# Layer-normalised online-gradient recurrence gated by a top-6 mixture of experts

A Trainium2 kernel in Tile, and a series of changes to it. Each change is traced through the code, then its result is given.

The kernel walks 64 tiles of 16 time steps by 8 batch rows, so that each tile fills 128 partitions. For groups of one, two or four tiles, `project`, `gates` and `solve_0` to `solve_6` build the gates and the inverse of a block-triangular system. `errors_1`, `errors_2` and `update` then carry the recurrent weight through the PSUM tile `wt_ps`, and `experts` and `finish` form the output. Matrix products run on the PE, most of them with operands split into high and low parts, while Vector, Scalar and GpSimd share the elementwise work. The table `events` fixes the order in which the steps are written, eight spots per tile, and PE and SP keep that order; other order comes from tracked dependencies and tile slots.

## The reference

~~~python
import numpy as np
import jax
import jax.numpy as jnp
def _softmax(x, axis=-1):
    return jax.nn.softmax(x, axis=axis)
def _gelu(x):
    return jax.nn.gelu(x, approximate=True)
def _silu(x):
    return jax.nn.silu(x)
def _sigmoid(x):
    return jax.nn.sigmoid(x)
def _layernorm(x, axis=-1, eps=1e-05):
    m = jnp.mean(x, axis=axis, keepdims=True)
    v = jnp.var(x, axis=axis, keepdims=True)
    return (x - m) / jnp.sqrt(v + eps)
def _scatter_add(tgt, idx, src, axis=0):
    return tgt.at[idx].add(src)
def _segment_sum(src, seg, n):
    return jax.ops.segment_sum(src, seg, n)
kernel_name = 'mk_recurrent_d1_jaxref_r4_e6d03b'
def setup_inputs(seed: int=0):
    np.random.seed(seed)
    _w = jnp.asarray
    def _L0_attn_setup():
        import jax, jax.numpy as jnp
        import numpy as np
        B, S, D = (8, 512, 256)
        key = jax.random.key(seed)
        k1, k2, k3, k4 = jax.random.split(key, 4)
        x = jax.random.normal(k1, (B, S, D), dtype=jnp.float32)
        W0 = jax.random.normal(k2, (D, D), dtype=jnp.float32) / jnp.sqrt(jnp.float32(D))
        Wkv = jax.random.normal(k3, (2 * D, D), dtype=jnp.float32) / jnp.sqrt(jnp.float32(D))
        bkv = jax.random.normal(k4, (2 * D,), dtype=jnp.float32) * 0.01
        eta = jnp.float32(0.1)
        return {'x': x, 'W0': W0, 'Wkv': Wkv, 'bkv': bkv, 'eta': eta}
    _L0_attn_in = _L0_attn_setup()
    def _L0_ffn_setup():
        import jax, jax.numpy as jnp
        import numpy as np
        HIDDEN = 256
        NUM_EXPERTS = 16
        TOP_K = 6
        EPS = 1e-10
        key = jax.random.key(seed)
        k1, k2, k3, k4 = jax.random.split(key, 4)
        tokens = jax.random.normal(k1, (4, 512, HIDDEN), dtype=jnp.float32)
        bound = 1.0 / np.sqrt(HIDDEN)
        router_w = jax.random.uniform(k2, (NUM_EXPERTS, HIDDEN), jnp.float32, -bound, bound)
        router_b = jax.random.uniform(k3, (NUM_EXPERTS,), jnp.float32, -bound, bound)
        expert_w = jax.random.normal(k4, (NUM_EXPERTS, HIDDEN, HIDDEN), dtype=jnp.float32) / np.sqrt(HIDDEN)
        return {'tokens': tokens, 'router_w': router_w, 'router_b': router_b, 'expert_w': expert_w}
    _L0_ffn_in = _L0_ffn_setup()
    _d = {'L0_attn_x': _L0_attn_in['x'], 'L0_attn_W0': _L0_attn_in['W0'], 'L0_attn_Wkv': _L0_attn_in['Wkv'], 'L0_attn_bkv': _L0_attn_in['bkv'], 'L0_attn_eta': _L0_attn_in['eta'], 'L0_ffn_router_w': _L0_ffn_in['router_w'], 'L0_ffn_router_b': _L0_ffn_in['router_b'], 'L0_ffn_expert_w': _L0_ffn_in['expert_w']}
    _x0 = _d['L0_attn_x']
    _d['L0_attn_x'] = jax.random.normal(jax.random.fold_in(jax.random.key(seed), 1), (8, 1024, 256), dtype=_x0.dtype)
    del _x0
    return _d
def reference(L0_attn_x, L0_attn_W0, L0_attn_Wkv, L0_attn_bkv, L0_attn_eta, L0_ffn_router_w, L0_ffn_router_b, L0_ffn_expert_w):
    def _L0_attn_ref(x, W0, Wkv, bkv, eta):
        import jax, jax.numpy as jnp
        import numpy as np
        B, S, D = (8, 512, 256)
        b, s, d = x.shape
        v = jnp.einsum('bsd,ed->bse', x, Wkv[d:, :]) + bkv[d:]
        scale = 2.0 / (b * d)
        def step(W, inp):
            xt, vt = inp
            y = xt @ W.T
            err = y - vt
            gW = scale * (err.T @ xt)
            return (W - eta * gW, y)
        xs = jnp.swapaxes(x, 0, 1)
        vs = jnp.swapaxes(v, 0, 1)
        _, ys = jax.lax.scan(step, W0, (xs, vs))
        return jnp.swapaxes(ys, 0, 1)
    def _L0_ffn_ref(tokens, router_w, router_b, expert_w):
        import jax, jax.numpy as jnp
        import numpy as np
        HIDDEN = 256
        NUM_EXPERTS = 16
        TOP_K = 6
        EPS = 1e-10
        B, S, H = tokens.shape
        E = expert_w.shape[0]
        T = B * S
        logits = jnp.einsum('bsh,eh->bse', tokens, router_w) + router_b
        probs = jax.nn.softmax(logits, axis=-1)
        top_p, top_i = jax.lax.top_k(probs, TOP_K)
        top_p = top_p / (jnp.sum(top_p, axis=-1, keepdims=True) + EPS)
        x = tokens.reshape(T, H)
        flat_i = top_i.reshape(T, TOP_K)
        flat_p = top_p.reshape(T, TOP_K)
        gate = jnp.zeros((T, E), dtype=flat_p.dtype)
        gate = gate.at[jnp.arange(T)[:, None], flat_i].add(flat_p)
        acc = jnp.maximum(jnp.sum(gate, axis=-1), EPS)
        out = jnp.zeros_like(x)
        for e in range(E):
            out = out + x @ expert_w[e] * gate[:, e:e + 1]
        out = (out / acc[:, None]).reshape(B, S, H)
        out = out + EPS * jnp.sum(top_p, axis=-1, keepdims=True)
        return out
    x = L0_attn_x
    xn = _layernorm(x, axis=-1)
    s = _L0_attn_ref(xn, L0_attn_W0, L0_attn_Wkv, L0_attn_bkv, L0_attn_eta)
    g = _silu(_L0_ffn_ref(xn, L0_ffn_router_w, L0_ffn_router_b, L0_ffn_expert_w))
    x = x + s * g
    return x
_drawn_inputs = setup_inputs
def setup_inputs(seed=0):
    import zlib
    import numpy as np
    out = dict(_drawn_inputs(seed))
    spreads = {}
    factors = {'L0_attn_bkv': 200.0}
    for name, (base, spread) in spreads.items():
        noise = np.random.default_rng([zlib.crc32(name.encode()), seed]).standard_normal(out[name].shape)
        drawn = base * np.exp(spread * noise) if base else spread * noise
        out[name] = jnp.asarray(drawn.astype(out[name].dtype))
    for name, factor in factors.items():
        out[name] = (out[name] * factor).astype(out[name].dtype)
    return out
~~~

## The kernel

This version passes the check below.

~~~python
from contextlib import ExitStack
import concourse.bass as bass
import concourse.tile as tile
from concourse import mybir
from concourse.masks import make_identity
from concourse._compat import with_exitstack
F32 = mybir.dt.float32
F32R = mybir.dt.float32r
AF = mybir.ActivationFunctionType
ALU = mybir.AluOpType
AX = mybir.AxisListType
PSUM = bass.MemoryType.PSUM
P = 128
Q = 32
TOP_K = 6
LN_EPS = 1e-5
EPS = 1e-10
ABSENT = -3.0e38
TAKEN = 3.0e38
GROUP = 4
AHEAD = 5
BY_PE = 4
ON_ACT = (1, 3, 5, 7, 9, 11)
@with_exitstack
def ttt_moe_kernel(
    ctx: ExitStack,
    tc: tile.TileContext,
    x: bass.AP,
    w0: bass.AP,
    wkv: bass.AP,
    bkv: bass.AP,
    eta: bass.AP,
    router_w: bass.AP,
    router_b: bass.AP,
    expert_w: bass.AP,
    out: bass.AP,
):
    nc = tc.nc
    B, S, D = x.shape
    NE = router_w.shape[0]
    KD = D // P
    TS = P // B
    NT = S // TS
    NPAIR = NE // 2
    NVR = D + NE
    NQ = P // Q
    assert D == 2 * P and TS * B == P and NT * TS == S and B == 8 and TS == 16
    const = ctx.enter_context(tc.tile_pool(name="const", bufs=1))
    state = ctx.enter_context(tc.tile_pool(name="state", bufs=2))
    xin = ctx.enter_context(tc.tile_pool(name="xin", bufs=10))
    prep = ctx.enter_context(tc.tile_pool(name="prep", bufs=AHEAD + 1))
    group = ctx.enter_context(tc.tile_pool(name="group", bufs=2))
    work = ctx.enter_context(tc.tile_pool(name="work", bufs=2))
    small = ctx.enter_context(tc.tile_pool(name="small", bufs=4))
    dram = ctx.enter_context(tc.tile_pool(name="dram", bufs=3, space=bass.MemoryType.DRAM))
    ps_misc = ctx.enter_context(tc.tile_pool(name="ps_misc", bufs=2, space=PSUM))
    ps_solve = ctx.enter_context(tc.tile_pool(name="ps_solve", bufs=1, space=PSUM))
    ps_exp = ctx.enter_context(tc.tile_pool(name="ps_exp", bufs=3, space=PSUM))
    ps_rec = ctx.enter_context(tc.tile_pool(name="ps_rec", bufs=1, space=PSUM))
    counts = [1, 1, 2]
    while sum(counts) < NT:
        counts.append(min(GROUP, NT - sum(counts)))
    where = []
    for n, c in enumerate(counts):
        where += [(n, sum(counts[:n]), j) for j in range(c)]
    x_tiles = {}
    def load(i):
        if i % 2 == 0:
            x_tiles[i // 2] = xin.tile([P, KD, D], F32, tag="in", name=f"x_{i // 2}")
        nc.sync.dma_start(
            out=x_tiles[i // 2][:, i % 2, :],
            in_=x[:, i * TS : (i + 1) * TS, :].rearrange("b t d -> t b d"),
        )
    def x_tile(i):
        return x_tiles[i // 2][:, i % 2, :]
    def solving(name):
        return ps_solve.tile([P, 512], F32, tag="solve", name=name)
    def misc(name):
        return ps_misc.tile([P, 512], F32, tag="misc", name=name)
    raws = {}
    def fetch_expert(e):
        raws[e] = xin.tile([P, KD, D], F32, tag="in", name=f"raw_{e}")
        nc.sync.dma_start(out=raws[e], in_=expert_w[e].rearrange("(k p) f -> p k f", p=P))
    load(0)
    r_raw = const.tile([NE, D], F32)
    nc.sync.dma_start(out=r_raw, in_=router_w)
    w_raw = const.tile([P, 2 * KD, D], F32)
    nc.sync.dma_start(out=w_raw[:, KD:, :], in_=wkv[D:, :].rearrange("(c p) d -> p c d", p=P))
    fetch_expert(0)
    fetch_expert(1)
    bias = const.tile([P, NVR], F32)
    nc.sync.dma_start(out=bias[:, D:], in_=router_b.partition_broadcast(P))
    eta_sb = const.tile([P, 1], F32)
    nc.sync.dma_start(out=eta_sb, in_=eta.partition_broadcast(P))
    fetch_expert(2)
    fetch_expert(3)
    nc.sync.dma_start(out=bias[:, :D], in_=bkv[D:].partition_broadcast(P))
    ident = const.tile([P, P], F32)
    make_identity(nc, ident)
    neg_half = const.tile([P, 1], F32)
    nc.gpsimd.memset(neg_half, -0.5)
    def split(hi, lo, src, engine=None):
        nc.scalar.copy(hi, src)
        (engine or nc.vector).tensor_sub(lo, src, hi.bitcast(F32))
    w_vr = [const.tile([P, KD, NVR], F32R, tag=f"w_vr{n}", name=f"w_vr{n}") for n in range(2)]
    def transpose_w():
        for k in range(KD):
            t = misc(f"wtr_{k}")
            for c in range(KD):
                nc.tensor.transpose(
                    t[:, c * P : (c + 1) * P], w_raw[:, KD + c, k * P : (k + 1) * P], ident
                )
            nc.tensor.transpose(t[:, D : D + NE], r_raw[:, k * P : (k + 1) * P], ident[:NE, :NE])
            split(w_vr[0][:, k, :], w_vr[1][:, k, :], t[:, :NVR])
    wt_ps = ps_rec.tile([P, KD * D], F32, tag="wt_ps", name="wt_ps")
    def new_state(i):
        hi = state.tile([P, KD, D], F32R, tag="wt_hi", name=f"wt_hi_{i}")
        lo = state.tile([P, KD, D], F32R, tag="wt_lo", name=f"wt_lo_{i}")
        split(hi.rearrange("p k e -> p (k e)"), lo.rearrange("p k e -> p (k e)"), wt_ps)
        return hi, lo
    def first_state():
        for n in range(2 * KD):
            k, c = n // KD, n % KD
            nc.tensor.matmul(
                wt_ps[:, k * D + c * P : k * D + (c + 1) * P],
                lhsT=w_raw[:, c, k * P : (k + 1) * P], rhs=ident,
                start=(n == 0), stop=True, skip_group_check=True,
            )
        return new_state(0)
    we = [const.tile([P, KD, NE, D], F32R, tag=f"we{n}", name=f"we{n}") for n in range(2)]
    def split_experts(pair):
        for e in (2 * pair, 2 * pair + 1):
            split(we[0][:, :, e, :], we[1][:, :, e, :], raws.pop(e), nc.gpsimd if e % 2 else nc.vector)
    def at(b, size=Q):
        return slice(b * size, (b + 1) * size)
    class Prepared:
        pass
    tiles = {}
    def layernorm(i):
        q = tiles[i] = Prepared()
        xt = x_tile(i)
        st = small.tile([P, nc.vector.BN_STATS_DIM], F32, tag="st", name=f"st_{i}")
        nc.vector.bn_stats(st, xt)
        mv = small.tile([P, nc.vector.BN_AGGR_DIM], F32, tag="mv", name=f"mv_{i}")
        nc.vector.bn_aggr(mv, st)
        ve = small.tile([P, 1], F32, tag="ve", name=f"ve_{i}")
        nc.gpsimd.tensor_scalar_add(ve, mv[:, 1:2], LN_EPS)
        rstd = small.tile([P, 1], F32, tag="rstd", name=f"rstd_{i}")
        nc.gpsimd.tensor_tensor(rstd, ve, neg_half, ALU.pow)
        q.xn = work.tile([P, D], F32, tag="xn", name=f"xn_{i}", bufs=3)
        nc.vector.tensor_scalar(q.xn, xt, mv[:, 0:1], rstd, ALU.subtract, ALU.mult)
        if i < BY_PE:
            return
        q.xT = work.tile([P, KD * P], F32, tag="xT", name=f"xT_{i}", bufs=3)
        xr = work.tile([P, D], F32, tag="xr", name=f"xr_{i}")
        nc.vector.transpose(
            xr.rearrange("p (c k t) -> p k c t", c=NQ, k=KD),
            q.xn.rearrange("p (k c t) -> p k c t", c=NQ, k=KD),
        )
        bounce = dram.tile([NQ, Q, NQ, KD * Q], F32, tag="bounce", name=f"bounce_{i}")
        nc.sync.dma_start(out=bounce.rearrange("b d c f -> (b d) (c f)"), in_=xr)
        for c in range(NQ):
            nc.sync.dma_start(
                out=q.xT[at(c), :].rearrange("p (b f) -> p b f", b=NQ),
                in_=bounce[:, :, c, :].rearrange("b d f -> d b f"),
            )
    def transpose_x(i):
        q = tiles[i]
        q.xT_two = prep.tile([P, KD, 2, P], F32R, tag="xT_two", name=f"xT_two_{i}")
        q.xT_hi, q.xT_lo = q.xT_two[:, :, 0, :], q.xT_two[:, :, 1, :]
        if i < BY_PE:
            t = misc(f"xtr_{i}")
            for k in range(KD):
                nc.tensor.transpose(t[:, k * P : (k + 1) * P], q.xn[:, k * P : (k + 1) * P], ident)
            split(q.xT_hi, q.xT_lo, t[:, : KD * P].rearrange("p (k t) -> p k t", k=KD))
        else:
            hi, lo = (a.rearrange("p k (b t) -> p k b t", b=NQ) for a in (q.xT_hi, q.xT_lo))
            split(hi, lo, q.xT.rearrange("p (b k t) -> p k b t", b=NQ, k=KD))
        q.xn_hi = prep.tile([P, D], F32R, tag="xn_hi", name=f"xn_hi_{i}")
        q.xn_lo = prep.tile([P, D], F32R, tag="xn_lo", name=f"xn_lo_{i}")
        split(q.xn_hi, q.xn_lo, q.xn, nc.gpsimd)
    def accumulate(o, hi, lo, rhs_hi, rhs_lo, first=True, **kw):
        terms = [t for a, b, r in zip(hi, lo, rhs_hi) for t in ((a, r), (b, r))]
        terms += zip(hi, rhs_lo)
        for m, (a, b) in enumerate(terms):
            nc.tensor.matmul(
                o, lhsT=a, rhs=b, start=first and m == 0, stop=(m == len(terms) - 1), **kw
            )
    def project(i, g, j):
        q = tiles[i]
        gram = misc(f"gram_{i}")
        for k in range(KD):
            nc.tensor.matmul(
                gram[:, : 2 * P], lhsT=q.xT_hi[:, k, :],
                rhs=q.xT_two[:, k, :, :].rearrange("p n t -> p (n t)"),
                start=(k == 0), stop=(k == KD - 1), skip_group_check=True,
            )
        q.gram, q.cross = gram, work.tile([P, P], F32R, tag="cross", name=f"cross_{i}")
        nc.scalar.copy(q.cross, gram[:, P : 2 * P])
        vr = misc(f"vr_{i}")
        accumulate(
            vr[:, :NVR],
            [q.xT_hi[:, k, :] for k in range(KD)], [q.xT_lo[:, k, :] for k in range(KD)],
            [w_vr[0][:, k, :] for k in range(KD)], [w_vr[1][:, k, :] for k in range(KD)],
        )
        nc.vector.tensor_add(g.lg[:, j, :NE], vr[:, D:NVR], bias[:, D:])
        q.vr = vr
    def project_end(i, g, j):
        q = tiles[i]
        nc.tensor.matmul(
            q.gram[:, :P], lhsT=q.cross, rhs=ident_r, start=False, stop=True, skip_group_check=True
        )
        q.hv = prep.tile([P, D], F32, tag="hv", name=f"hv_{i}")
        nc.vector.scalar_tensor_tensor(
            q.hv, q.vr[:, :D], -0.5, half_b, op0=ALU.mult, op1=ALU.subtract
        )
        xx = work.tile([P, P], F32, tag="xx", name=f"xx_{i}")
        nc.vector.tensor_add(xx, q.gram[:, :P], q.cross.bitcast(F32))
        nc.vector.tensor_mul(g.a[:, j, :, :], xx.unsqueeze(1).broadcast_to([P, 2, P]), masks)
    layernorm(0)
    transpose_w()
    ident_r = const.tile([P, P], F32R)
    nc.scalar.copy(ident_r, ident)
    ident_q = const.tile([P, Q], F32)
    for b in range(NQ):
        nc.scalar.copy(ident_q[at(b), :], ident[at(b), at(b)])
    neg_c = const.tile([P, 1], F32)
    nc.vector.tensor_scalar_mul(neg_c, eta_sb, -2.0 / (B * D))
    half_b = const.tile([P, D], F32)
    nc.gpsimd.tensor_scalar_mul(half_b, bias[:, :D], 0.5)
    ones = const.tile([P, P], F32)
    nc.gpsimd.memset(ones, 1.0)
    keep = const.tile([P, 2, P], F32)
    nc.gpsimd.affine_select(
        out=keep[:, 0, :], in_=ones, compare_op=ALU.is_ge, fill=0.0, base=-B,
        pattern=[[-B, TS], [0, B]], channel_multiplier=1,
    )
    nc.gpsimd.affine_select(
        out=keep[:, 1, :], in_=ones, compare_op=ALU.is_gt, fill=0.0, base=0,
        pattern=[[B, TS], [0, B]], channel_multiplier=-1,
    )
    masks = const.tile([P, 2, P], F32)
    nc.vector.tensor_scalar_mul(masks, keep, neg_c)
    u_full, t_half = [], []
    for n in range(2):
        u = const.tile([P, GROUP, P], F32, tag=f"u_{n}", name=f"u_{n}")
        nc.gpsimd.memset(u, 0.0)
        u_full.append(u)
        t = const.tile([P // 2, GROUP, P // 2], F32, tag=f"t_{n}", name=f"t_{n}")
        nc.gpsimd.memset(t, 0.0)
        t_half.append(t)
    stores = {}
    def open_group(n, first, count):
        m, j = first // GROUP, first % GROUP
        if j == 0:
            store = stores[m] = Prepared()
            store.a = group.tile([P, GROUP, 2, P], F32, tag="a", name=f"a_{m}")
            store.lg = group.tile([P, GROUP, NE + 2], F32, tag="lg", name=f"lg_{m}")
            nc.gpsimd.memset(store.lg[:, :, NE:], ABSENT)
            store.u, store.t = u_full[m % 2], t_half[m % 2]
            store.u_hi = group.tile([P, GROUP, P], F32R, tag="u_hi", name=f"u_hi_{m}")
            store.u_lo = group.tile([P, GROUP, P], F32R, tag="u_lo", name=f"u_lo_{m}")
            for name in ("q1", "q2", "uq", "tq", "z"):
                setattr(store, name, group.tile([P, GROUP, Q], F32, tag=name, name=f"{name}_{m}", bufs=1))
            store.z2 = group.tile([P // 2, GROUP, P // 2], F32, tag="z2", name=f"z2_{m}", bufs=1)
        g = Prepared()
        g.n, g.first, g.count = n, first, count
        for name, t in vars(stores[m]).items():
            setattr(g, name, t[:, j : j + count])
        return g
    def gates(g):
        n, c = g.n, g.count
        def wide(name, w=NE, bufs=2):
            return group.tile([P, GROUP, w], F32, tag=name, name=f"{name}_{n}", bufs=bufs)[:, :c, :]
        def narrow(name):
            return group.tile([P, GROUP], F32, tag=name, name=f"{name}_{n}", bufs=4)[:, :c]
        lg, top, d, ex = g.lg, wide("top", 8), wide("d"), wide("ex")
        marked, chosen, gate = wide("marked", NE + 2), wide("chosen"), wide("gate", bufs=4)
        for j in range(c):
            nc.vector.max(top[:, j, :], lg[:, j, :NE])
        nc.vector.tensor_sub(d, lg[:, :, :NE], top[:, :, 0:1].broadcast_to([P, c, NE]))
        nc.vector.memset(top[:, :, TOP_K:], ABSENT)
        nc.scalar.activation(ex, d, AF.Exp)
        for j in range(c):
            nc.vector.match_replace(
                marked[:, j, :], in_to_replace=top[:, j, :], in_values=lg[:, j, :], imm_value=TAKEN
            )
        s_all, s_top, den, r_den = narrow("s_all"), narrow("s_top"), narrow("den"), narrow("r_den")
        total, acc, eps_sum = narrow("total"), narrow("acc"), narrow("eps_sum")
        nc.vector.tensor_reduce(s_all, ex, AX.X, ALU.add)
        nc.vector.scalar_tensor_tensor(
            chosen, marked[:, :, :NE], TAKEN, ex, op0=ALU.is_equal, op1=ALU.mult
        )
        nc.vector.tensor_reduce(s_top, chosen, AX.X, ALU.add)
        nc.vector.scalar_tensor_tensor(den, s_all, EPS, s_top, op0=ALU.mult, op1=ALU.add)
        nc.vector.reciprocal(r_den, den)
        nc.vector.tensor_mul(total, s_top, r_den)
        nc.vector.scalar_tensor_tensor(acc, total, EPS, den, op0=ALU.max, op1=ALU.mult)
        nc.vector.reciprocal(acc, acc)
        nc.vector.tensor_mul(gate, chosen, acc.unsqueeze(2).broadcast_to([P, c, NE]))
        nc.vector.tensor_scalar_mul(eps_sum, total, EPS)
        for j in range(c):
            q = tiles[g.first + j]
            q.gate, q.eps_sum = gate[:, j, :], eps_sum[:, j : j + 1]
            q.u_hi, q.u_lo = g.u_hi[:, j, :], g.u_lo[:, j, :]
    def step_q(g, name, rhs, out):
        c = g.count
        ps = solving(f"{name}_ps_{g.n}")
        for j in range(c):
            for b in range(P // Q):
                nc.tensor.matmul(
                    ps[at(b), j * Q : (j + 1) * Q], lhsT=g.a[at(b), j, 0, at(b)],
                    rhs=rhs[at(b), j, :], start=True, stop=True, skip_group_check=True,
                )
        nc.vector.tensor_add(
            out, ps[:, : c * Q].rearrange("p (j q) -> p j q", q=Q),
            ident_q.unsqueeze(1).broadcast_to([P, c, Q]),
        )
    def solve_0(g):
        c = g.count
        for b in range(P // Q):
            nc.vector.tensor_add(
                g.q1[at(b)], g.a[at(b), :, 1, at(b)],
                ident_q[at(b), :].unsqueeze(1).broadcast_to([Q, c, Q]),
            )
    def solve_1(g):
        step_q(g, "q2", g.q1, g.q2)
    def solve_2(g):
        c = g.count
        step_q(g, "uq", g.q2, g.uq)
        nc.vector.transpose(
            g.tq.rearrange("p j q -> p (j q)"), g.uq.rearrange("p j q -> p (j q)")
        )
        for b in range(P // Q):
            nc.gpsimd.tensor_copy(g.u[at(b), :, at(b)], g.uq[at(b)])
        for b in range(2):
            nc.gpsimd.tensor_copy(g.t[at(b), :, at(b)], g.tq[at(b)])
    def solve_3(g):
        c = g.count
        ps = solving(f"z_ps_{g.n}")
        for j in range(c):
            o = slice(j * Q, (j + 1) * Q)
            for a, b in ((0, 1), (2, 3)):
                nc.tensor.matmul(
                    ps[at(a), o], lhsT=g.a[at(b), j, 0, at(a)], rhs=g.uq[at(b), j, :],
                    start=True, stop=True, skip_group_check=True,
                )
            nc.tensor.matmul(
                ps[at(1), o], lhsT=g.a[at(0), j, 1, at(1)], rhs=g.tq[at(0), j, :],
                start=True, stop=True, skip_group_check=True,
            )
        nc.scalar.copy(
            g.z[: 3 * Q].rearrange("p j q -> p (j q)"), ps[: 3 * Q, : c * Q]
        )
    def solve_4(g):
        c = g.count
        ps = solving(f"y_ps_{g.n}")
        for j in range(c):
            o = slice(j * Q, (j + 1) * Q)
            for b, lhs in ((0, g.tq), (2, g.tq), (1, g.uq)):
                nc.tensor.matmul(
                    ps[at(b), o], lhsT=lhs[at(b), j, :], rhs=g.z[at(b), j, :],
                    start=True, stop=True, skip_group_check=True,
                )
        for b, o in ((0, g.u[at(0), :, at(1)]), (1, g.t[at(1), :, at(0)]), (2, g.u[at(2), :, at(3)])):
            nc.scalar.copy(o, ps[at(b), : c * Q].rearrange("p (j q) -> p j q", q=Q))
    H = P // 2
    def solve_5(g):
        c = g.count
        ps = solving(f"z2_ps_{g.n}")
        for j in range(c):
            nc.tensor.matmul(
                ps[:H, j * H : (j + 1) * H], lhsT=g.a[H:, j, 0, :H], rhs=g.u[H:, j, H:],
                start=True, stop=True, skip_group_check=True,
            )
        nc.scalar.copy(g.z2.rearrange("p j q -> p (j q)"), ps[:H, : c * H])
    def solve_6(g):
        c = g.count
        ps = solving(f"y2_ps_{g.n}")
        for j in range(c):
            nc.tensor.matmul(
                ps[:H, j * H : (j + 1) * H], lhsT=g.t[:, j, :], rhs=g.z2[:, j, :],
                start=True, stop=True, skip_group_check=True,
            )
        nc.scalar.copy(g.u[:H, :, H:], ps[:H, : c * H].rearrange("p (j q) -> p j q", q=H))
        split(g.u_hi, g.u_lo, g.u)
    solve = [solve_1, solve_2, solve_3, solve_4, solve_5, solve_6]
    def errors_1(i):
        q = tiles[i]
        q.pe = ps_rec.tile([P, 2 * D], F32, tag="pe", name=f"pe_{i}")
        hi, lo = wt
        accumulate(
            q.pe[:, :D],
            [q.xT_hi[:, k, :] for k in range(KD)], [q.xT_lo[:, k, :] for k in range(KD)],
            [hi[:, k, :] for k in range(KD)], [lo[:, k, :] for k in range(KD)],
        )
        q.p = work.tile([P, D], F32, tag="p", name=f"p_{i}")
        nc.vector.scalar_tensor_tensor(
            q.p, q.hv, 2.0, q.pe[:, :D], op0=ALU.mult, op1=ALU.add
        )
        q.p_hi = work.tile([P, D], F32R, tag="p_hi", name=f"p_hi_{i}")
        q.p_lo = work.tile([P, D], F32R, tag="p_lo", name=f"p_lo_{i}")
        split(q.p_hi, q.p_lo, q.p)
    def errors_2(i):
        q = tiles[i]
        e = q.pe[:, D:]
        accumulate(e, [q.u_hi], [q.u_lo], [q.p_hi], [q.p_lo])
        q.step_hi = work.tile([P, D], F32R, tag="step_hi", name=f"step_hi_{i}")
        nc.scalar.mul(q.step_hi, e, neg_c)
        q.step_lo = work.tile([P, D], F32R, tag="step_lo", name=f"step_lo_{i}")
        nc.vector.scalar_tensor_tensor(
            q.step_lo, e, neg_c, q.step_hi.bitcast(F32), op0=ALU.mult, op1=ALU.subtract
        )
        q.hy = work.tile([P, D], F32, tag="hy", name=f"hy_{i}")
        nc.vector.scalar_tensor_tensor(q.hy, e, 0.5, q.hv, op0=ALU.mult, op1=ALU.subtract)
    def update(i):
        nonlocal wt
        q = tiles[i]
        for k in range(KD):
            kk = slice(k * P, (k + 1) * P)
            accumulate(
                wt_ps[:, k * D : (k + 1) * D],
                [q.xn_hi[:, kk]], [q.xn_lo[:, kk]], [q.step_hi], [q.step_lo],
                first=False, skip_group_check=True,
            )
        wt = new_state(i + 1)
    def experts(i, pair):
        q = tiles[i]
        if pair == 0:
            q.mix = [None, None]
        h = ps_exp.tile([P, 2 * D], F32, tag="h", name=f"h_{i}_{pair}")
        two = slice(2 * pair, 2 * pair + 2)
        rhs = [
            [w[:, k, two, :].rearrange("p e f -> p (e f)") for k in range(KD)] for w in we
        ]
        accumulate(
            h, [q.xT_hi[:, k, :] for k in range(KD)], [q.xT_lo[:, k, :] for k in range(KD)], *rhs
        )
        for j in range(2):
            e = 2 * pair + j
            he, gate = h[:, j * D : (j + 1) * D], q.gate[:, e : e + 1]
            if e in ON_ACT:
                part = work.tile([P, D], F32, tag="part", name=f"part_{i}_{e}", bufs=3)
                nc.scalar.mul(part, he, gate)
                if q.mix[1] is not None:
                    new = work.tile([P, D], F32, tag="mix_1", name=f"mix_{i}_{e}", bufs=3)
                    nc.gpsimd.tensor_add(new, q.mix[1], part)
                    part = new
                q.mix[1] = part
            else:
                new = work.tile([P, D], F32, tag=f"mix_{j}", name=f"mix_{i}_{e}", bufs=3)
                if q.mix[j] is None:
                    nc.vector.tensor_scalar(new, he, gate, q.eps_sum, ALU.mult, ALU.add)
                else:
                    nc.vector.scalar_tensor_tensor(
                        new, he, gate, q.mix[j], op0=ALU.mult, op1=ALU.add
                    )
                q.mix[j] = new
    def finish(i):
        q = tiles[i]
        xt = x_tile(i)
        m = work.tile([P, D], F32, tag="m", name=f"m_{i}")
        nc.vector.tensor_add(m, q.mix[0], q.mix[1])
        th = work.tile([P, D], F32, tag="th", name=f"th_{i}")
        nc.scalar.activation(th, m, AF.Tanh, scale=0.5)
        my = work.tile([P, D], F32, tag="my", name=f"my_{i}")
        nc.gpsimd.tensor_mul(my, m, q.hy)
        o = work.tile([P, D], F32, tag="o", name=f"o_{i}")
        nc.vector.scalar_tensor_tensor(o, th, 1.0, my, op0=ALU.add, op1=ALU.mult)
        nc.gpsimd.tensor_add(o, o, xt)
        nc.sync.dma_start(
            out=out[:, i * TS : (i + 1) * TS, :].rearrange("b t d -> t b d"), in_=o
        )
    opened = {}
    def project_x(i):
        n, first, j = where[i]
        if n not in opened:
            opened[n] = open_group(n, first, counts[n])
        project(i, opened[n], j)
        if j == counts[n] - 1:
            gates(opened[n])
    def project_y(i):
        n, first, j = where[i]
        project_end(i, opened[n], j)
        if j == counts[n] - 1:
            solve_0(opened[n])
    def solve_x(n, m):
        solve[m](opened[n])
    events = {}
    def put(slot, pair, what, *args):
        events.setdefault((slot, pair), []).append((what, args))
    chain = {0: (3, 7, 9), 1: (11, 13, 15), 2: (17, 20, 22), 3: (24, 26, 28), 4: (31, 36, 38)}
    for i in range(NT):
        spots = chain.get(i, (8 * i, 8 * i + 3, 8 * i + 5))
        for what, spot in zip((errors_1, errors_2, update), spots):
            if what is not update or i + 1 < NT:
                put(spot // 8, spot % 8, what, i)
        if i + 1 < NT:
            put(i + 1, 1, finish, i)
    solves = {0: range(1, 7), 1: (7, 8, 9, 10, 11, 12), 2: range(14, 20), 3: (29, 30, 32, 33, 34, 35)}
    for n, c in enumerate(counts):
        f = 8 * sum(counts[:n])
        spots = solves.get(n, (f - 10, f - 8, f - 6, f - 4, f - 2, f))
        for m, spot in enumerate(spots):
            put(spot // 8, spot % 8, solve_x, n, m)
    preps = {1: 5, 2: 9, 3: 11, 4: 17, 5: 19, 6: 25, 7: 27, 8: 33, 9: 35}
    for i in range(1, NT):
        spot = preps.get(i, 8 * (i - AHEAD) + 1)
        norm, turn = {1: (1, 4), 2: (6, 8), 3: (8, 10)}.get(i, (spot - 10, spot - 1))
        fetch = max(4, spot - 21)
        if i >= BY_PE:
            put(fetch // 8, fetch % 8, load, i)
        put(norm // 8, norm % 8, layernorm, i)
        put(turn // 8, turn % 8, transpose_x, i)
        put(spot // 8, spot % 8, project_x, i)
        put((spot + 1) // 8, (spot + 1) % 8, project_y, i)
    ctx.enter_context(tc.manual_schedule(engines={mybir.EngineType.PE, mybir.EngineType.SP}))
    transpose_x(0)
    split_experts(0)
    load(1)
    for e in range(4, NE):
        fetch_expert(e)
        if e == 5:
            nc.sync.dma_start(out=w_raw[:, :KD, :], in_=w0.rearrange("(c p) d -> p c d", p=P))
        if e in (9, 11):
            load(2 if e == 9 else 3)
    project_x(0)
    project_y(0)
    for i in range(NT):
        for pair in range(NPAIR):
            if i == 0 and pair == 1:
                wt = first_state()
            for what, args in events.get((i, pair), []):
                what(*args)
            if i == 0 and pair + 1 < NPAIR:
                split_experts(pair + 1)
            experts(i, pair)
    finish(NT - 1)
_INS = [
    "L0_attn_x", "L0_attn_W0", "L0_attn_Wkv", "L0_attn_bkv", "L0_attn_eta",
    "L0_ffn_router_w", "L0_ffn_router_b", "L0_ffn_expert_w",
]
def kernel(**inputs):
    import numpy as _np
    import concourse.bacc as _bacc
    import concourse.tile as _tile
    from concourse import mybir as _mybir
    from concourse.bass_utils import run_bass_kernel_spmd as _run
    nc = _bacc.Bacc("TRN2", target_bir_lowering=False, num_devices=1)
    arrays, args = {}, []
    for name in _INS:
        a = _np.ascontiguousarray(_np.atleast_1d(_np.asarray(inputs[name])))
        arrays[f"in_{name}_dram"] = a
        args.append(
            nc.dram_tensor(f"in_{name}_dram", a.shape, _mybir.dt.from_np(a.dtype), kind="ExternalInput").ap()
        )
    shape = tuple(inputs["L0_attn_x"].shape)
    args.append(nc.dram_tensor("out_0_dram", shape, _mybir.dt.float32, kind="ExternalOutput").ap())
    with _tile.TileContext(nc, schedule_with_timeline_sim=True) as tc:
        ttt_moe_kernel(tc, *args)
    r = _run(nc, [arrays], core_ids=[0])
    return r.results[0]["out_0_dram"]
~~~

## The check

Each version is built for the chip and then run in the instruction-level simulator with its race detector on. The run must end, and the outputs must be finite and agree with the reference within bounds. A version can fail by a data race (a PSUM bank conflict among them), a semaphore race, a deadlock, NaN or inf, wrong values, a read of memory that it has not written, or a refusal by the build. The simulator fills memory that was never written with NaN and refuses most reads of bytes that still belong to an earlier tile. Tile gives a tile its slot at its first write; tiles of one tag take their slots in the order in which the code first writes them, while other ready work may be reordered; a deadlock over slots is found when the kernel is built.

## Change 1, to the kernel above

~~~diff
--- before.py
+++ after.py
@@ -46,8 +46,9 @@
     NQ = P // Q
     assert D == 2 * P and TS * B == P and NT * TS == S and B == 8 and TS == 16
     const = ctx.enter_context(tc.tile_pool(name="const", bufs=1))
+    stage = ctx.enter_context(tc.tile_pool(name="stage", bufs=2))
     state = ctx.enter_context(tc.tile_pool(name="state", bufs=2))
-    xin = ctx.enter_context(tc.tile_pool(name="xin", bufs=10))
+    xin = ctx.enter_context(tc.tile_pool(name="xin", bufs=AHEAD + 6))
     prep = ctx.enter_context(tc.tile_pool(name="prep", bufs=AHEAD + 1))
     group = ctx.enter_context(tc.tile_pool(name="group", bufs=2))
     work = ctx.enter_context(tc.tile_pool(name="work", bufs=2))
~~~

The change adds a pool named `stage` with two buffers, from which no tile is drawn, and raises the `xin` pool from ten buffers to `AHEAD + 6`, which is eleven. Two things are to be checked: whether every `x_*` and `raw_*` tile of tag `in` gets a free slot in the order of first writes, and whether all SBUF pools together fit in a partition with `xin` enlarged.

`stage` receives no `tile()` call, so it takes no bytes. Tag `in` is first written as `x_0`, `raw_0` to `raw_9`, `x_1`, `raw_10` to `raw_15`, then `x_2`. Eleven slots cover `x_0` through `raw_9`. `x_1` and `raw_10` take what `split_experts(0)` releases, and the rest take what later splits release. Those splits take their input from `raw_*` tiles fetched earlier and wait for no later load, so every tile listed finds a slot.

Per partition, with slots padded to 32 bytes, `const` holds 87,072 bytes, of which `we` is 65,536. `state` takes 8,192, `prep` 6 × 5,120 = 30,720, `group` 24,832, and `xin` now 11 × 2,048 = 22,528. The sum is 173,344. The Trainium skill's page "SBUF — State Buffer" gives about 208 KiB usable, 212,992 bytes, which leaves about 39,648 for the next pool.

That pool is `work`. Its five three-slot tags take 15,360 bytes, eleven two-slot tags of 1,024 bytes take 22,528, and `cross` and `xx` take 2,048. The total, 39,936, exceeds what remains, so `work` cannot be placed.

Verdict: the build refuses it.

Result: the version was refused by the build.

~~~text
ValueError: Not enough space for pool "work" with 39 kb per partition, max_allocated=0 in MemoryType.SB. There was 38.5625 kb per partition left
  Pool allocated at kernel.py:54
  line 561, in kernel: ttt_moe_kernel(tc, *args)
~~~

## Change 2, to the kernel above

~~~diff
--- before.py
+++ after.py
@@ -497,16 +497,19 @@
                 put(spot // 8, spot % 8, what, i)
         if i + 1 < NT:
             put(i + 1, 1, finish, i)
-    solves = {0: range(1, 7), 1: (7, 8, 9, 10, 11, 12), 2: range(14, 20), 3: (29, 30, 32, 33, 34, 35)}
+    solves = {
+        0: (1, 2, 3, 4, 5, 6), 1: (9, 10, 12, 13, 13, 14), 2: (15, 17, 18, 19, 20, 21),
+        3: (30, 31, 33, 34, 35, 36),
+    }
     for n, c in enumerate(counts):
         f = 8 * sum(counts[:n])
         spots = solves.get(n, (f - 10, f - 8, f - 6, f - 4, f - 2, f))
         for m, spot in enumerate(spots):
             put(spot // 8, spot % 8, solve_x, n, m)
-    preps = {1: 5, 2: 9, 3: 11, 4: 17, 5: 19, 6: 25, 7: 27, 8: 33, 9: 35}
+    preps = {1: 6, 2: 10, 3: 12, 4: 17, 5: 19, 6: 25, 7: 27, 8: 33, 9: 35}
     for i in range(1, NT):
         spot = preps.get(i, 8 * (i - AHEAD) + 1)
-        norm, turn = {1: (1, 4), 2: (6, 8), 3: (8, 10)}.get(i, (spot - 10, spot - 1))
+        norm, turn = {1: (1, 4), 2: (7, 9), 3: (8, 8)}.get(i, (spot - 10, spot - 1))
         fetch = max(4, spot - 21)
         if i >= BY_PE:
             put(fetch // 8, fetch % 8, load, i)
~~~

The change moves the spots of the solve steps for groups 1 to 3, and of the layernorm, transpose and projection of the first tiles, leaving `chain` unchanged. Two things are to be checked: whether `transpose_x(3)`, sharing spot 8 with `layernorm(3)`, follows the write of its `xn`, and whether `solve_6` writes each `u_hi` and `u_lo` before the `errors_2` that reads them.

For tile 3 both `norm` and `turn` are 8, and the loop calls `put(norm // 8, norm % 8, layernorm, i)` before the `put` of `transpose_x`. A list in `events` runs in the order of its `put` calls. `layernorm(3)` returns early because 3 is below `BY_PE`, with `q.xn` already written. `transpose_x(3)` therefore reads a written tile.

`chain` still puts `errors_2` of tile 1 at spot 13. The new `solves` row for group 1 is (9, 10, 12, 13, 13, 14), so `solve_6`, whose final `split(g.u_hi, g.u_lo, g.u)` writes entry 1 of `u_hi_0`, stands at spot 14. By spot 13 only group 0's `solve_6`, at spot 6, has written that tile, and only entry 0.

The first matmul of `accumulate(e, [q.u_hi], [q.u_lo], [q.p_hi], [q.p_lo])` thus takes entry 1 unwritten. The later write cannot order an earlier read, and PE keeps its written order. Tile 2 repeats the fault, 20 against 21, and tile 4 shares spot 36 with `chain` put first; both come after spot 13.

Verdict: it reads memory that it has not written, or goes out of bounds.

Result: the version read memory that it had not written, or went out of bounds.

~~~text
RuntimeError: Attempt to read data for sbuf tensor u_hi_0_217 (id: 55) accessed memory that's uninitialized
~~~

## Change 3, to the kernel above

~~~diff
--- before.py
+++ after.py
@@ -227,7 +227,7 @@
     neg_c = const.tile([P, 1], F32)
     nc.vector.tensor_scalar_mul(neg_c, eta_sb, -2.0 / (B * D))
     half_b = const.tile([P, D], F32)
-    nc.gpsimd.tensor_scalar_mul(half_b, bias[:, :D], 0.5)
+    nc.scalar.mul(half_b, bias[:, :D], 0.5)
     ones = const.tile([P, P], F32)
     nc.gpsimd.memset(ones, 1.0)
     keep = const.tile([P, 2, P], F32)
@@ -246,7 +246,7 @@
         u = const.tile([P, GROUP, P], F32, tag=f"u_{n}", name=f"u_{n}")
         nc.gpsimd.memset(u, 0.0)
         u_full.append(u)
-        t = const.tile([P // 2, GROUP, P // 2], F32, tag=f"t_{n}", name=f"t_{n}")
+        t = const.tile([P, GROUP // 2, P // 2], F32, tag=f"t_{n}", name=f"t_{n}")
         nc.gpsimd.memset(t, 0.0)
         t_half.append(t)
     stores = {}
@@ -262,11 +262,20 @@
             store.u_lo = group.tile([P, GROUP, P], F32R, tag="u_lo", name=f"u_lo_{m}")
             for name in ("q1", "q2", "uq", "tq", "z"):
                 setattr(store, name, group.tile([P, GROUP, Q], F32, tag=name, name=f"{name}_{m}", bufs=1))
-            store.z2 = group.tile([P // 2, GROUP, P // 2], F32, tag="z2", name=f"z2_{m}", bufs=1)
+            store.z2 = group.tile([P, GROUP // 2, P // 2], F32, tag="z2", name=f"z2_{m}", bufs=1)
         g = Prepared()
         g.n, g.first, g.count = n, first, count
         for name, t in vars(stores[m]).items():
-            setattr(g, name, t[:, j : j + count])
+            if name in ("t", "z2"):
+                setattr(g, name, t)
+            else:
+                setattr(g, name, t[:, j : j + count])
+        g.halves = []
+        for odd in range(2):
+            js = [n for n in range(count) if (j + n) % 2 == odd]
+            if js:
+                g.halves.append((odd, slice(js[0], js[-1] + 1, 2), slice((j + js[0]) // 2, (j + js[-1]) // 2 + 1)))
+        g.half_of = [((j + n) % 2, (j + n) // 2) for n in range(count)]
         return g
     def gates(g):
         n, c = g.n, g.count
@@ -332,9 +341,10 @@
             g.tq.rearrange("p j q -> p (j q)"), g.uq.rearrange("p j q -> p (j q)")
         )
         for b in range(P // Q):
-            nc.gpsimd.tensor_copy(g.u[at(b), :, at(b)], g.uq[at(b)])
-        for b in range(2):
-            nc.gpsimd.tensor_copy(g.t[at(b), :, at(b)], g.tq[at(b)])
+            nc.scalar.copy(g.u[at(b), :, at(b)], g.uq[at(b)])
+        for odd, js, ms in g.halves:
+            for b in range(2):
+                nc.scalar.copy(g.t[at(2 * odd + b), ms, at(b)], g.tq[at(b), js])
     def solve_3(g):
         c = g.count
         ps = solving(f"z_ps_{g.n}")
@@ -362,27 +372,31 @@
                     ps[at(b), o], lhsT=lhs[at(b), j, :], rhs=g.z[at(b), j, :],
                     start=True, stop=True, skip_group_check=True,
                 )
-        for b, o in ((0, g.u[at(0), :, at(1)]), (1, g.t[at(1), :, at(0)]), (2, g.u[at(2), :, at(3)])):
-            nc.scalar.copy(o, ps[at(b), : c * Q].rearrange("p (j q) -> p j q", q=Q))
+        y = ps[:, : c * Q].rearrange("p (j q) -> p j q", q=Q)
+        for b in (0, 2):
+            nc.scalar.copy(g.u[at(b), :, at(b + 1)], y[at(b)])
+        for odd, js, ms in g.halves:
+            nc.scalar.copy(g.t[at(2 * odd + 1), ms, at(0)], y[at(1), js])
     H = P // 2
     def solve_5(g):
-        c = g.count
-        ps = solving(f"z2_ps_{g.n}")
-        for j in range(c):
+        ps = solving(f"z2_ps_{g.n}").rearrange("p (m h) -> p m h", h=H)
+        for j, (odd, m) in enumerate(g.half_of):
             nc.tensor.matmul(
-                ps[:H, j * H : (j + 1) * H], lhsT=g.a[H:, j, 0, :H], rhs=g.u[H:, j, H:],
+                ps[at(odd, H), m, :], lhsT=g.a[H:, j, 0, :H], rhs=g.u[H:, j, H:],
                 start=True, stop=True, skip_group_check=True,
             )
-        nc.scalar.copy(g.z2.rearrange("p j q -> p (j q)"), ps[:H, : c * H])
+        for odd, js, ms in [(None, None, slice(0, g.count // 2))] if g.count == GROUP else g.halves:
+            rows = slice(0, P) if odd is None else at(odd, H)
+            nc.scalar.copy(g.z2[rows, ms, :], ps[rows, ms, :])
     def solve_6(g):
-        c = g.count
-        ps = solving(f"y2_ps_{g.n}")
-        for j in range(c):
+        ps = solving(f"y2_ps_{g.n}").rearrange("p (m h) -> p m h", h=H)
+        for odd, m in g.half_of:
             nc.tensor.matmul(
-                ps[:H, j * H : (j + 1) * H], lhsT=g.t[:, j, :], rhs=g.z2[:, j, :],
+                ps[at(odd, H), m, :], lhsT=g.t[at(odd, H), m, :], rhs=g.z2[at(odd, H), m, :],
                 start=True, stop=True, skip_group_check=True,
             )
-        nc.scalar.copy(g.u[:H, :, H:], ps[:H, : c * H].rearrange("p (j q) -> p j q", q=H))
+        for odd, js, ms in g.halves:
+            nc.scalar.copy(g.u[:H, js, H:], ps[at(odd, H), ms, :])
         split(g.u_hi, g.u_lo, g.u)
     solve = [solve_1, solve_2, solve_3, solve_4, solve_5, solve_6]
     def errors_1(i):
@@ -489,7 +503,10 @@
     events = {}
     def put(slot, pair, what, *args):
         events.setdefault((slot, pair), []).append((what, args))
-    chain = {0: (3, 7, 9), 1: (11, 13, 15), 2: (17, 20, 22), 3: (24, 26, 28), 4: (31, 36, 38)}
+    chain = {
+        0: (3, 8, 10), 1: (12, 17, 19), 2: (21, 23, 25), 3: (27, 29, 31), 4: (33, 38, 40),
+        5: (42, 45, 47), 6: (49, 51, 53),
+    }
     for i in range(NT):
         spots = chain.get(i, (8 * i, 8 * i + 3, 8 * i + 5))
         for what, spot in zip((errors_1, errors_2, update), spots):
@@ -497,13 +514,16 @@
                 put(spot // 8, spot % 8, what, i)
         if i + 1 < NT:
             put(i + 1, 1, finish, i)
-    solves = {0: range(1, 7), 1: (7, 8, 9, 10, 11, 12), 2: range(14, 20), 3: (29, 30, 32, 33, 34, 35)}
+    solves = {
+        0: (1, 2, 3, 4, 5, 6), 1: (9, 10, 12, 13, 14, 15), 2: (15, 16, 18, 19, 20, 21),
+        3: (30, 31, 33, 34, 35, 36),
+    }
     for n, c in enumerate(counts):
         f = 8 * sum(counts[:n])
         spots = solves.get(n, (f - 10, f - 8, f - 6, f - 4, f - 2, f))
         for m, spot in enumerate(spots):
             put(spot // 8, spot % 8, solve_x, n, m)
-    preps = {1: 5, 2: 9, 3: 11, 4: 17, 5: 19, 6: 25, 7: 27, 8: 33, 9: 35}
+    preps = {1: 6, 2: 10, 3: 12, 4: 17, 5: 19, 6: 25, 7: 27, 8: 33, 9: 35}
     for i in range(1, NT):
         spot = preps.get(i, 8 * (i - AHEAD) + 1)
         norm, turn = {1: (1, 4), 2: (6, 8), 3: (8, 10)}.get(i, (spot - 10, spot - 1))
~~~

The change packs `t` and `z2` by tile parity into two partition halves, moves several GpSimd operations to the Scalar engine, and respaces `chain`, `solves` and `preps`. Two things are to be checked: whether `g.halves` and `g.half_of` name the same rows and columns of `t`, `z2` and PSUM for every group, and whether each `solve_6` precedes the `errors_2` that reads its `u_hi` and `u_lo`.

`half_of` gives ((j + n) % 2, (j + n) // 2): (0, 0) for group 0, (1, 0) for group 1, (0, 1) and (1, 1) for group 2, and all four pairs for a full group. `halves` agrees: group 1 has `odd` 1 with `ms` 0:1, group 2 has `ms` 1:2 for both parities, and a full group pairs `js` 0:3:2 and 1:4:2 with `ms` 0:2. `solve_2` and `solve_4` fill `t` at rows 64 × `odd`, and its unwritten block keeps the memset zero. `solve_5` writes PSUM and `z2` at the same cells; its whole-tile copy occurs only when all four are written. `solve_6` multiplies `g.t[at(odd, H), m, :]` with `g.z2[at(odd, H), m, :]` on identical partitions, and `js` and `ms` have equal lengths in the copy to `u`.

`solve_6` stands at spots 6, 15, 21 and 36 for groups 0 to 3. The first `errors_2` of each stands at 8, 17, 23 and 38. Later groups have `f` against `f + 3`. Each of these reads is therefore traced after its write and depends on it. `finish(1)` shares spot 17 with `errors_2(1)`, which is put first. At spot 10 `transpose_x(3)` is put after `project_x(2)`, while `gram_2` and `vr_2` hold both `misc` slots; the Vector write of `hv_2`, which waits for no later PE work, is the last read of `vr_2` and releases its slot.

Verdict: it passes the check.

Result: the version passed the check.
